# A change to a kernel

A Trainium2 kernel in raw Bass. Each change is traced through the code before it is run; then its result is given, and at the end why.

## The inputs

From the reference program:

~~~python
kernel_name = 'mk_perceiver_d2_seqx_r2_dd84e4'
~~~

The reference program's inputs, by name, type and shape:

~~~text
x: float32 [1, 512, 512]
ctx_1024: float32 [1, 8192, 512]
pos_BxS2: int32 [1, 8192]
mask_Bx1xSxS2_ik1: int32 [1, 1, 512, 8192]
L0_xattn_Wv: float32 [32, 32]
L0_xattn_Wk: float32 [32, 32]
L0_xattn_Wq: float32 [32, 32]
L0_xattn_Wo: float32 [512, 512]
L0_xattn_bo: float32 [512]
L0_attn_in_proj_w: float32 [512, 2048]
L0_attn_conv_w: float32 [1024, 4]
L0_attn_conv_b: float32 [1024]
L0_attn_x_proj_w: float32 [1024, 64]
L0_attn_dt_proj_w: float32 [32, 1024]
L0_attn_dt_proj_b: float32 [1024]
L0_attn_A_log: float32 [1024, 16]
L0_attn_D: float32 [1024]
L0_attn_out_proj_w: float32 [1024, 512]
L0_attn_ln_g: float32 [512]
L0_attn_ln_b: float32 [512]
L0_ffn_gate_w: float32 [8, 512]
L0_ffn_gate_bias: float32 [8]
L0_ffn_Wu: float32 [8, 2048, 512]
L0_ffn_bu: float32 [8, 2048]
L0_ffn_Wd: float32 [8, 512, 2048]
L0_ffn_bd: float32 [8, 512]
L0_ffn_sWu: float32 [2048, 512]
L0_ffn_sbu: float32 [2048]
L0_ffn_sWd: float32 [512, 2048]
L0_ffn_sbd: float32 [512]
L1_xattn_Wq: float32 [512, 512]
L1_xattn_Wk: float32 [512, 512]
L1_xattn_Wv: float32 [512, 512]
L1_xattn_Wo: float32 [512, 512]
L1_xattn_bo: float32 [512]
L1_attn_slope_rate: float32 [8, 1, 1]
L1_attn_qkvu_w: float32 [2048, 512]
L1_attn_qkvu_b: float32 [2048]
L1_attn_out_w: float32 [512, 512]
L1_attn_out_b: float32 [512]
L1_attn_theta: float32 [8, 1, 64]
L1_ffn_w_qkv: float32 [512, 1536]
L1_ffn_w_o: float32 [512, 512]
L1_ffn_g1: float32 [512]
L1_ffn_b1: float32 [512]
L1_ffn_wg: float32 [512, 8]
L1_ffn_w1: float32 [8, 512, 2048]
L1_ffn_bb1: float32 [8, 2048]
L1_ffn_w2: float32 [8, 2048, 512]
L1_ffn_bb2: float32 [8, 512]
L1_ffn_g2: float32 [512]
L1_ffn_b2: float32 [512]
~~~

## The kernel

This version passes the check below. Parts that the changes do not touch are left out, as marked.

~~~python
from contextlib import ExitStack
import concourse.bass as bass
from concourse import mybir
F32 = mybir.dt.float32
F32R = mybir.dt.float32r
BF16 = mybir.dt.bfloat16
F8 = mybir.dt.float8e4
I32 = mybir.dt.int32
ALU = mybir.AluOpType
ACT = mybir.ActivationFunctionType
AXIS_X = mybir.AxisListType.X
P = 128
T = 512
D = 512
S2 = 8192
TT = T // P
DT = D // P
H = 16
DH = D // H
E = 8
# ... lines 21 to 30 left out
NST = 16
DTR = 32
GT = DIN // P
NH = 4
LH = 8
LD = D // LH
FU = 4
NU = FF // (FU * P)
# ... lines 39 to 43 left out
        self.ctx = ctx
        self.live, self.old, self.cleared = [], [], []
        self.ntmp = 0
        self.ident = self.sbuf(ctx, "ident", [P, P], F32)
        self.ident_big = self.sbuf(ctx, "ident_big", [P, P], BF16)
        self.ones = self.sbuf(ctx, "ones", [P, P], F32)
        self.x = self.sbuf(ctx, "x", [P, TT, D], F32)
        self.xnT = self.sbuf(ctx, "xnT", [P, DT, T], F32)
        self.psum = ctx.enter_context(nc.psum_tensor("psum", [P, 8, 512], F32))
    def bank(self, n):
        return self.psum[:, n, :]
    def sbuf(self, ctx, name, shape, dt):
        self.ntmp += 1
        return ctx.enter_context(self.nc.sbuf_tensor(f"{name}_{self.ntmp}", shape, dt))
    def sem(self, name, keep=False):
        self.ntmp += 1
        s = self.nc.alloc_semaphore(name=f"{name}_{self.ntmp}")
        if not keep:
            self.live.append(s)
        return s
# ... lines 64 to 73 left out
def matmuls(e, out, terms, start=True, stop=True):
    ins = None
    for n, (lhsT, rhs) in enumerate(terms):
        ins = e.matmul(out, lhsT, rhs, start=start and n == 0, stop=stop and n == len(terms) - 1)
    return ins
# ... lines 79 to 81 left out
    s_x, s_zero = k.sem("s_x_loaded"), k.sem("s_ident_cleared")
    with k.nc.Block() as block:
        @block.sync
        def _(e):
            e.dma_start(k.x[:], k.i["x"].rearrange("o (i p) d -> p (o i) d", p=P)).then_inc(s_x, 16)
            e.wait_ge(s_x, 16)
            k.clear_old(e)
# ... lines 89 to 107 left out
        self.s_root = k.sem("s_ln_root")
        self.s_scaled = k.sem("s_ln_scaled")
        self.s_rec = k.sem("s_ln_rec")
        self.s_rows = k.sem("s_ln_rows")
# ... lines 112 to 121 left out
    def act_root(self, a):
        a.wait_ge(self.s_var, 1)
        a.activation(self.rstd[:], self.rstd[:], ACT.Sqrt).then_inc(self.s_root, 1)
# ... lines 125 to 151 left out
    def dve_turned(self, v, dst, gain=None):
# ... lines 153 to 175 left out
        norm = Norm(k, ctx)
# ... lines 177 to 182 left out
        s_out = [k.sem("s_k1v1_stored") for _ in range(2)]
        s_cxhi, s_cxlo, s_mask = k.sem("s_cx_hi"), k.sem("s_cx_lo"), k.sem("s_mask_k")
        s_kmm, s_khi, s_klo = k.sem("s_k_mm"), k.sem("s_k_hi"), k.sem("s_k_lo")
        s_vmm, s_vcp = k.sem("s_v_mm"), k.sem("s_v_copied")
# ... lines 187 to 271 left out
            def _(e):
                e.memset(m4[:], 0.0).then_inc(s_clear, 1)
# ... lines 274 to 354 left out
        self.part = [k.sbuf(ctx, f"q_{n}", [P, DT, T], F32R) for n in ("hi", "lo")]
        self.s_mm, self.s_hi, self.s_lo = k.sem("s_q_mm"), k.sem("s_q_hi"), k.sem("s_q_lo")
        self.s_out = k.sem("s_q_stored")
# ... lines 358 to 395 left out
    s_v = [k.sem("s_v") for _ in range(2)]
# ... lines 397 to 407 left out
    s_maskq, s_proj, s_xadd = k.sem("s_mask_q_done"), k.sem("s_proj"), k.sem("s_x_added")
# ... lines 409 to 575 left out
            def head_rows(h):
                g = slice(DH * (h % 4), DH * (h % 4) + DH)
                e.wait_ge(s_head, h + 1)
                e.activation(attT[g, h // 4, :], misc[0:DH, :], ACT.Copy).then_inc(s_att, 1)
                if h % 4 == 0 and h > 0:
                    e.wait_ge(s_rec, 2 * (h // 4))
                e.activation(den4[g, :], misc[DH:2 * DH, :], ACT.Copy).then_inc(s_att, 1)
# ... lines 583 to 736 left out
                    def _(e):
                        q.sp(e)
                        k.clear_old(e)
                    @block.tensor
                    def _(e):
                        q.pe(e, lambda c: [(m4[:], k.xnT[:, c, :])])
                    @block.scalar
                    def _(e):
                        q.act(e)
                    @block.vector
                    def _(e):
                        q.dve(e)
# ... lines 749 to 771 left out
                    def _(e):
                        e.dma_start(wq3[:], k.i["L1_xattn_WqT3"].rearrange("(k p) (h n) -> p k h n", p=P, n=QROWS)
                                    ).then_inc(s_wq3, 16)
                        e.dma_start(x_rows, k.x[:]).then_inc(s_kept, 16)
                        q.sp(e)
                        e.wait_ge(s_kept, 16)
                        k.clear_old(e)
# ... lines 779 to 788 left out
                    def _(e):
                        norm.act_root(e)
                        e.wait_ge(s_wq3, 16)
                        for c in range(DT):
                            e.activation(wq[:, c, :].rearrange("p (h n) -> p h n", n=DH), wq3[:, c, :, 0:DH], ACT.Copy
                                         ).then_inc(s_wq, 1)
                        q.act(e)
                    @block.tensor
                    def _(e):
                        norm.pe_turn(e, xn)
                        e.wait_ge(s_wq, DT)
                        e.wait_ge(norm.s_xT, DT)
                        q.pe(e, lambda c: [(wq[:, d, c * P:(c + 1) * P], k.xnT[:, d, :]) for d in range(DT)])
# ... lines 802 to 811 left out
        xn = k.sbuf(ctx, "xn", [P, TT, D], F32)
# ... lines 813 to 817 left out
        first, second = Norm(k, ctx), Norm(k, ctx)
        s_w = [k.sem("s_in_proj") for _ in range(DT)]
        s_c, s_pad = k.sem("s_cols"), k.sem("s_padded")
        s_whi, s_wlo, s_wlo3 = k.sem("s_w_hi"), k.sem("s_w_lo"), k.sem("s_w_lo_last")
        s_xhi, s_xlo = k.sem("s_x_hi"), k.sem("s_x_lo")
        s_proj, s_taken, s_conv, s_silu = k.sem("s_proj"), k.sem("s_u_taken"), k.sem("s_conv"), k.sem("s_silu")
# ... lines 824 to 836 left out
            def _(e):
                for c in range(DT - 1):
                    e.wait_ge(s_whi, c + 1)
                    e.tensor_tensor(w_part[1][:, c, :], w[:, c, :], w_part[0][:, c, :].bitcast(F32), ALU.subtract
                                    ).then_inc(s_wlo, 1)
                for b in range(3):
                    e.memset(up[b][:, 0:PAD], 0.0).then_inc(s_pad, 1)
# ... lines 844 to 925 left out
        s_w = k.sem("s_scanw")
# ... lines 927 to 931 left out
            def _(e):
                e.dma_start(xp[:], k.i["L0_attn_x_proj_w"].rearrange("(k p) n -> p k n", p=P)).then_inc(s_w, 16)
                e.dma_start(dtw[:], k.i["L0_attn_dt_proj_w"]).then_inc(s_w, 16)
                e.dma_start(dtb[:], k.i["L0_attn_dt_proj_bC"]).then_inc(s_w, 16)
                e.dma_start(dcol[:], k.i["L0_attn_DC"]).then_inc(s_w, 16)
                e.dma_start(a[:], k.i["L0_attn_A_log"].rearrange("(k p) n -> p k n", p=P)).then_inc(s_w, 16)
                k.clear_old(e)
# ... lines 939 to 999 left out
    last = GT * NST
# ... lines 1001 to 1004 left out
        s_h, s_c, s_sum, s_y, s_z = k.sem("s_states"), k.sem("s_c_states"), k.sem("s_y_sum"), k.sem("s_y"), k.sem("s_yz")
# ... lines 1006 to 1015 left out
            def _(e):
                e.dma_start(k.xnT[:], out_w[:, 0:DT, :]).then_inc(s_half, 16)
                k.clear_old(e)
            @block.scalar
            def _(e):
                for n in range(last):
                    if n >= n_da:
                        e.wait_ge(s_h, n - n_da + 1)
                    m, st = divmod(n, NST)
                    e.activation(da(n), delta[:, m, :], ACT.Exp, scale=a[:, m, st:st + 1]).then_inc(s_da, 1)
            @block.gpsimd
            def _(e):
                for step in range(GT * per):
                    m, g = divmod(step, per)
                    if step >= n_db:
                        e.wait_ge(s_sum, NH * (step - n_db + 1))
                    e.tensor_tensor(db[step % n_db][:], du[:, m, :].unsqueeze(1).to_broadcast([P, NH, T]),
                                    bc[0][:, g * NH:(g + 1) * NH, :], ALU.mult).then_inc(s_db, 1)
# ... lines 1034 to 1060 left out
            def _(e):
                for n in range(last):
                    m, st = divmod(n, NST)
                    if st == 0 and m >= 2:
                        e.wait_ge(s_y, m - 1)
                    e.wait_ge(s_c, n + 1)
                    e.matmul(y(m), k.ident[:], db_of(n), start=st == 0, stop=st == NST - 1).then_inc(s_sum, 1)
# ... lines 1068 to 1089 left out
                def _(e):
                    e.dma_start(w[:], out_w[:, DT:, :]).then_inc(s_w, 16)
                    k.clear_old(e)
                @block.tensor
                def _(e):
                    e.wait_ge(s_half, 16)
                    e.wait_ge(s_w, 16)
                    for i in range(TT):
                        rows = slice(i * P, (i + 1) * P)
                        matmuls(e, k.bank(i), [(zs[:, c, rows], k.xnT[:, c, :]) for c in range(DT)] +
                                [(zs[:, c, rows], w[:, c - DT, :]) for c in range(DT, GT)]).then_inc(s_mm, 1)
                @block.vector
                def _(e):
                    for i in range(TT):
                        e.wait_ge(s_mm, i + 1)
                        e.tensor_tensor(k.x[:, i, :], k.x[:, i, :], k.bank(i), ALU.add).then_inc(s_x, 1)
# ... lines 1106 to 1108 left out
GRP = 4
# ... lines 1110 to 1131 left out
        self.k, self.to, self.w_gate, self.bias_row, self.softmax = k, routes, w_gate, bias_row, softmax
        self.s = k.sbuf(tmp, "scores", [P, TT, E], F32)
        self.before = k.sbuf(tmp, "before", [P, E, E], F32)
# ... lines 1135 to 1146 left out
        self.first = k.sbuf(tmp, "spill_first", [P, E], F32)
        self.spread = k.sbuf(tmp, "spread", [P, E, E], F32)
        self.at = k.sbuf(tmp, "slot_of_expert", [P, TT, E], F32)
# ... lines 1150 to 1169 left out
        g.affine_select(out=self.before[:], in_=self.before[:], compare_op=ALU.is_gt, fill=0.0, base=0,
                        pattern=[[1, E], [-1, E]], channel_multiplier=0).then_inc(self.s_const, 1)
        g.affine_select(out=self.tri[:], in_=self.tri[:], compare_op=ALU.is_gt, fill=0.0, base=0,
                        pattern=[[1, P]], channel_multiplier=-1).then_inc(self.s_const, 1)
# ... lines 1174 to 1181 left out
        both = self.sel[2]
# ... lines 1183 to 1316 left out
        self.part = [k.sbuf(tmp, f"up_bias_{n}", [P, P], F32R) for n in ("hi", "lo")]
        self.down_part = [k.sbuf(tmp, f"down_bias_{n}", [E, D], F32R) for n in ("hi", "lo")]
        self.s_mm, self.s_hi, self.s_lo = k.sem("s_bias_mm"), k.sem("s_bias_hi"), k.sem("s_bias_lo")
        self.s_out = k.sem("s_bias_stored")
# ... lines 1321 to 1342 left out
        self.src, self.part = src, part
# ... lines 1344 to 1352 left out
def sparse_experts(k, ctx, rows, route, bias, up_w, down_w, func, acc, pick, spare):
# ... lines 1354 to 1379 left out
    with nc.Block() as block:
# ... lines 1381 to 1535 left out
        def _(e):
# ... lines 1537 to 1569 left out
            for s in range(UNITS + 1):
# ... lines 1571 to 1575 left out
                g, at = divmod(s, GRP * NU)
# ... lines 1577 to 1588 left out
class SharedExpert:
    def __init__(self, k, ctx, up_w, down_w, up_b, down_b, acc, func, scale):
        self.k, self.up_w, self.down_w, self.up_b, self.down_b = k, up_w, down_w, up_b, down_b
        self.acc, self.func, self.scale = acc, func, scale
        self.last = NU * FU
        self.x_part = [k.sbuf(ctx, f"x_{n}", [P, DT, T], F32R) for n in ("hi", "lo")]
        self.raw = [[k.sbuf(ctx, f"{n}_raw", [P, FU, D], F32) for n in ("up", "down")] for _ in range(2)]
        self.part = [[[k.sbuf(ctx, f"{n}_{h}", [P, FU, D], F32R) for h in ("hi", "lo")] for n in ("up", "down")]
                     for _ in range(2)]
# ... lines 1598 to 1657 left out
    def pe_down(self, e, s):
# ... lines 1659 to 1663 left out
        for i in range(TT):
# ... lines 1665 to 1667 left out
            ins = matmuls(e, self.k.bank(i), [(self.h_part[r][a][:, cols], self.part[b][1][c][:, j, :])
# ... lines 1669 to 1694 left out
def l0_experts(k):
    with ExitStack() as outer:
        xn = k.sbuf(outer, "xn", [P, TT, D], F32)
        x_part = [k.sbuf(outer, f"x_rows_{n}", [P, TT, D], F32R) for n in ("hi", "lo")]
        to = Routes(k, outer)
        with ExitStack() as ctx:
# ... lines 1701 to 1708 left out
            bias = BiasRows(k, ctx, cols, down_b)
            rows = Rows(k, xn, x_part)
            ex = SharedExpert(k, ctx, k.i["L0_ffn_sWu"], k.i["L0_ffn_sWd"], up_b, shared_b[:], k.x, ACT.Gelu, 0.1)
            s_w = k.sem("s_moe0")
            with k.nc.Block() as block:
                @block.sync
                def _(e):
                    e.dma_start(up_b[:], k.i["L0_ffn_sbuC"]).then_inc(s_w, 16)
                    e.dma_start(cols[:], k.i["L0_ffn_buC"]).then_inc(s_w, 16)
                    e.dma_start(down_b[:], k.i["L0_ffn_bd"]).then_inc(s_w, 16)
                    e.dma_start(shared_b[:], k.i["L0_ffn_sbd"].rearrange("(o n) -> o n", o=1)).then_inc(s_w, 16)
                    e.dma_start(gw[:], k.i["L0_ffn_gate_wT"].rearrange("(k p) n -> p k n", p=P)).then_inc(s_w, 16)
                    e.dma_start(gb[:], k.i["L0_ffn_gate_bias"].rearrange("(o n) -> o n", o=1)).then_inc(s_w, 16)
# ... lines 1722 to 1725 left out
                def _(e):
                    route.pool(e)
                @block.tensor
                def _(e):
# ... lines 1730 to 1737 left out
                    e.wait_ge(s_w, 96)
# ... lines 1739 to 1741 left out
                def _(e):
# ... lines 1743 to 1752 left out
                    e.wait_ge(s_w, 96)
                    ex.act(e, also)
                @block.vector
                def _(e):
# ... lines 1757 to 1766 left out
                    norm.dve_rows(e, xn, k.x)
                    norm.dve_turned(e, k.xnT)
                    ex.dve_first_split(e)
                    ex.dve_x(e)
                    ex.dve(e, also)
            k.block_over()
        with ExitStack() as ctx:
            pick = k.sbuf(ctx, "pick", [P, TT, GRP * P], F32R)
            sparse_experts(k, ctx, rows, to, bias, k.i["L0_ffn_Wu"], k.i["L0_ffn_Wd"], ACT.Gelu, k.x, pick[:],
                           k.xnT)
PI = 3.141592653589793
MAGIC = 12582912.0
C1 = 6.28125
C2 = 0.0019350051879882812
C3 = 2 * PI - C1 - C2
# ... lines 1782 to 2001 stand in the diff
def causal_projections(k, ctx, xn, v, stack, causal, loads):
    nc, i = k.nc, k.i
    with ExitStack() as tmp:
        w = k.sbuf(tmp, "w_qkv", [P, DT, 3 * D], F32)
        qT = k.sbuf(tmp, "qT", [P, DT, T], F32)
        kT = k.sbuf(tmp, "kT", [P, DT, T], F32)
        part = [k.sbuf(tmp, n, [P, DT, T], F32R) for n in ("part_hi", "part_lo")]
        norm = Norm(k, tmp)
        s_w, s_causal, s_stack = k.sem("s_ffnw"), k.sem("s_causal"), k.sem("s_stack")
        s_qkmm, s_qkcp, s_vmm, s_vcp = k.sem("s_qk_mm"), k.sem("s_qk_copied"), k.sem("s_v_mm"), k.sem("s_v_copied")
        s_hi, s_lo = k.sem("s_part_hi"), k.sem("s_part_lo")
        with nc.Block() as block:
            @block.sync
            def _(e):
                e.dma_start(w[:], i["L1_ffn_w_qkv"].rearrange("(k p) n -> p k n", p=P)).then_inc(s_w, 16)
                for dst, src, sem in loads:
                    e.dma_start(dst, src).then_inc(sem, 16)
                for n in range(2):
                    e.wait_ge(s_lo, n + 1)
                    for r, lo in enumerate(((0, 1, 0), (0, 0, 1))[n]):
                        for g in range(4):
                            e.dma_start(stack[n][r * DH:(r + 1) * DH, g, :, :].bitcast(F32),
                                        part[lo][g * DH:(g + 1) * DH, :, :].bitcast(F32)).then_inc(s_stack, 16)
# ... lines 2025 to 2027 left out
            def _(e):
                e.memset(causal[:], 0.0).then_inc(s_causal, 1)
                e.wait_ge(s_causal, 1)
                e.affine_select(out=causal[:], in_=causal[:], compare_op=ALU.is_ge, fill=NEG_BIG, base=(TT - 1) * P,
                                pattern=[[-1, (TT - 1) * P + T]], channel_multiplier=1)
            @block.tensor
            def _(e):
                norm.pe_turn(e, xn)
                e.wait_ge(norm.s_xT, DT)
                e.wait_ge(s_w, 16)
                for n in range(2 * DT):
# ... lines 2039 to 2041 left out
                    matmuls(e, k.bank(2 + n % 2), [(w[:, c, cols], k.xnT[:, c, :]) for c in range(DT)]
                            ).then_inc(s_qkmm, 1)
                for m in range(TT):
# ... lines 2045 to 2048 left out
                    matmuls(e, k.bank(2 + m % 2), [(k.xnT[:, c, m * P:(m + 1) * P], w[:, c, 2 * D:]) for c in range(DT)]
                            ).then_inc(s_vmm, 1)
            @block.scalar
            def _(e):
                norm.act_root(e)
                for n in range(2 * DT):
                    e.wait_ge(s_qkmm, n + 1)
                    e.activation((qT, kT)[n // DT][:, n % DT, :], k.bank(2 + n % 2), ACT.Copy).then_inc(s_qkcp, 1)
                for m in range(TT):
                    e.wait_ge(s_vmm, m + 1)
                    e.activation(v[:, m, :], k.bank(2 + m % 2), ACT.Copy).then_inc(s_vcp, 1)
# ... lines 2060 to 2072 left out
def causal_heads(k, ctx, v, stack, causal):
# ... lines 2074 to 2080 left out
    s_val, s_att = k.sem("s_values"), k.sem("s_att")
    scale = DH ** -0.5
# ... lines 2083 to 2086 left out
    with nc.Block() as block:
        @block.sync
        def _(e):
            k.clear_old(e)
        @block.tensor
        def _(e):
# ... lines 2093 to 2099 left out
            def turn(n):
# ... lines 2101 to 2104 left out
                for m in range(i + 1):
                    ins = e.transpose(k.bank(3 + n % 3)[:, m * P:(m + 1) * P], s_sb[n % NS][:, m * P:(m + 1) * P],
                                      k.ident[:])
                ins.then_inc(s_turn, 1)
            def values(n):
# ... lines 2110 to 2115 left out
                for m in range(i + 1):
                    for g in range(NG):
                        ins = e.matmul(out[g * DH:(g + 1) * DH, :], v[:, m, (h + g) * DH:(h + g + 1) * DH],
# ... lines 2119 to 2177 left out
def causal_to_routes(k, hh, gain2, x_part, to):
    nc, i = k.nc, k.i
    with ExitStack() as outer:
# ... lines 2181 to 2183 left out
        xn = k.sbuf(outer, "xn", [P, TT, D], F32)
# ... lines 2185 to 2199 left out
        with ExitStack() as ctx:
            norm = Norm(k, ctx)
            route = Router(k, ctx, to, gw, None, True)
            bias = BiasRows(k, ctx, cols, down_b)
            rows = Rows(k, hh, x_part)
            s_proj, s_o, s_xb = k.sem("s_o_mm"), k.sem("s_o_added"), k.sem("s_x_plus_b2")
            with nc.Block() as block:
                @block.sync
                def _(e):
                    bias.sp(e)
                    k.clear_old(e)
                @block.gpsimd
                def _(e):
                    route.pool(e)
# ... lines 2214 to 2226 left out
                def _(e):
                    e.wait_ge(s_small, 7 * 16)
                    bias.act(e)
                    norm.act_root(e)
                    e.wait_ge(norm.s_rows, TT)
                    rows.act(e)
                    route.act(e)
# ... lines 2234 to 2251 left out
def l1_ffn(k):
    nc, i = k.nc, k.i
    with ExitStack() as outer:
# ... lines 2255 to 2257 left out
        to = Routes(k, outer)
        rows, bias = causal_to_routes(k, hh, gain2, x_part, to)
# ... lines 2260 to 2263 left out
        last = Norm(k, outer)
        s_out = [k.sem("s_out") for _ in range(TT)]
        with nc.Block() as block:
            @block.vector
            def _(e):
                last.dve_variance(e, hh)
                last.dve_rows_gained(e, k.x, hh, gain2[:], lambda m: k.x[:, m, :])
            @block.scalar
            def _(e):
                last.act_root(e)
            @block.sync
            def _(e):
                rows = k.out.rearrange("o (i p) d -> p (o i) d", p=P)
                for m in range(TT):
                    e.wait_ge(last.s_rows, m + 1)
                    e.dma_start(rows[:, m, :], k.x[:, m, :]).then_inc(s_out[m], 16)
                for m in range(TT):
                    e.wait_ge(s_out[m], 16)
# ... lines 2282 to 2290 left out
def _laid_out(inputs):
    import numpy as np
    a = {k: np.asarray(v) for k, v in inputs.items()}
    def columns(v):
        return v.reshape(-1, P).T
# ... lines 2296 to 2302 left out
    ctx = a["ctx_1024"][0]
    mask = a["mask_Bx1xSxS2_ik1"][0, 0]
    d = {"x": a["x"], "ctxT": ctx.T, "mask": mask, "maskT": mask.T,
         "ctx_heads": ctx.reshape(KT, P, H, DH).transpose(2, 1, 0, 3).reshape(H, P, KT * DH)}
    for k in ("L0_xattn_Wq", "L0_xattn_Wk", "L0_xattn_bo", "L0_attn_in_proj_w", "L0_attn_conv_w",
              "L0_attn_x_proj_w", "L0_attn_dt_proj_w", "L0_attn_A_log", "L0_attn_out_proj_w", "L0_ffn_bd",
              "L0_ffn_sbd", "L0_ffn_gate_bias", "L1_xattn_bo", "L1_attn_slope_rate", "L1_attn_out_b",
# ... lines 2310 to 2315 left out
    for k in ("L0_attn_ln_g", "L0_attn_ln_b", "L0_attn_conv_b", "L0_attn_dt_proj_b", "L0_attn_D"):
        d[k + "C"] = columns(a[k])
    d["L0_ffn_buC"] = columns(a["L0_ffn_bu"].reshape(-1))
    d["L0_ffn_sbuC"] = columns(a["L0_ffn_sbu"])
    d["L1_ffn_bb1C"] = columns(a["L1_ffn_bb1"].reshape(-1))
    d["L1_xattn_WqT3"] = np.tile(a["L1_xattn_Wq"].T.reshape(D, H, 1, DH), (1, 1, 3, 1)).reshape(D, H * QROWS)
    d["L0_ffn_Wu"] = up(a["L0_ffn_Wu"].transpose(0, 2, 1))
    d["L0_ffn_sWu"] = up(a["L0_ffn_sWu"].T[None])[0]
    d["L0_ffn_Wd"] = down(a["L0_ffn_Wd"].transpose(0, 2, 1))
    d["L0_ffn_sWd"] = down(a["L0_ffn_sWd"].T[None])[0]
    d["L1_ffn_w1"] = up(a["L1_ffn_w1"])
# ... lines 2327 to 2338 stand in the diff
    import concourse.bacc as bacc
    from concourse.bass_utils import run_bass_kernel_spmd
    nc = bacc.Bacc("TRN2", target_bir_lowering=False, num_devices=1)
    arrays, aps = {}, {}
    for name, value in _laid_out(inputs).items():
        value = np.ascontiguousarray(value)
        arrays["in_" + name] = value
        aps[name] = nc.dram_tensor("in_" + name, value.shape, mybir.dt.from_np(value.dtype),
                                   kind="ExternalInput").ap()
    out = nc.dram_tensor("out_x", (1, T, D), F32, kind="ExternalOutput").ap()
# ... lines 2349 to 2351 left out
~~~

## The check

Each version is built for the chip and then run in the instruction-level simulator with its race detector on. The run must end, and the outputs must be finite and agree with the reference within bounds. A version can fail by a data race, a semaphore race, a deadlock, NaN or inf, wrong values, a read of memory that it has not written, or a refusal by the build. The simulator fills memory that was never written with NaN and refuses most reads of bytes that still belong to an earlier tile.

## Change 1, to the kernel above

~~~diff
--- before.py
+++ after.py
@@ -1782,220 +1782,305 @@
 def l1_linear(k):
     nc, i = k.nc, k.i
     with ExitStack() as ctx:
-        w = {n: k.sbuf(ctx, f"w_{n}", [P, DT, c], F32)
-             for n, c in (("q", LH * P), ("k", LH * P), ("v", D), ("u", D), ("o", D))}
-        tab = k.sbuf(ctx, "cos_sin", [P, LH, T], F32)
-        qk = [k.sbuf(ctx, "qk_cat", [P, T], F32) for _ in range(4)]
-        theta = k.sbuf(ctx, "theta", [P, LH], F32)
-        shift = k.sbuf(ctx, "shift", [P, 1], F32)
-        bqk = k.sbuf(ctx, "b_qk", [P, 2, LH], F32)
+        w = {n: k.sbuf(ctx, f"w_{n}", [P, DT, D], F32) for n in "qkuvo"}
+        tab = k.sbuf(ctx, "cos_sin", [P, 2, DT, T], F32)
+        turns = k.sbuf(ctx, "turns", [P, DT, T], F32)
+        q, kk = [k.sbuf(ctx, f"{n}_cos_sin", [P, 2, DT, T], F32) for n in "qk"]
+        theta, slope_c = [k.sbuf(ctx, n, [P, DT], F32) for n in ("theta", "slope_column")]
+        bqk = k.sbuf(ctx, "b_qk", [P, 2, DT], F32)
         bu = k.sbuf(ctx, "b_u", [P, DT], F32)
-        bv = k.sbuf(ctx, "b_v", [1, D], F32)
-        bo = k.sbuf(ctx, "b_o", [1, D], F32)
+        bv, bo = [k.sbuf(ctx, n, [P, D], F32) for n in ("b_v", "b_o")]
         slope = k.sbuf(ctx, "slope", [P, LH], F32)
         v = k.sbuf(ctx, "v", [P, TT, D], F32)
         uT = k.sbuf(ctx, "uT", [P, DT, T], F32)
-        oT = k.sbuf(ctx, "oT", [P, DT, T], F32)
-        tril = k.sbuf(ctx, "tril", [P, TT, T], F32)
+        tril = k.sbuf(ctx, "tril", [P, P], F32)
         idx = k.sbuf(ctx, "idx", [P, T], F32)
-        turns = k.sbuf(ctx, "turns", [P, T], F32)
-        frac = k.sbuf(ctx, "turn_shift", [P, 1], F32)
-        e_sb = [k.sbuf(ctx, "energy", [P, T], F32) for _ in range(3)]
-        mh = [k.sbuf(ctx, "decay", [P, TT, T], F32) for _ in range(2)]
-        xn = k.sbuf(ctx, "xn", [P, TT, D], F32)
+        decay = k.sbuf(ctx, "decay", [P, LH, P], F32)
+        block = k.sbuf(ctx, "head_blocks", [P, P], F32)
+        kt = [k.sbuf(ctx, "k_rows", [P, 2, TT, P], F32) for _ in range(2)]
+        e_sb = [k.sbuf(ctx, "energy", [P, 2, T], F32) for _ in range(2)]
+        kv = k.sbuf(ctx, "kv", [P, 2, TT, P], F32)
+        part = k.sbuf(ctx, "kv_sums", [P, 3, 2, P], F32)
+        state = [k.sbuf(ctx, "state", [P, 2, TT, P], F32) for _ in range(2)]
+        rs = k.sbuf(ctx, "rs", [P, TT], F32)
+        xn = k.sbuf(ctx, "xn_then_gated", [P, TT, D], F32)
+        gated, sq = xn, turns
         norm = Norm(k, ctx)
         s_c = k.sem("s_linc")
-        s_w = {n: k.sem("s_linw_" + n) for n in "uvqko"}
-        s_tril, s_idx, s_shift = k.sem("s_tril"), k.sem("s_idx"), k.sem("s_shift")
+        s_w = {n: k.sem("s_linw_" + n) for n in w}
+        s_tril, s_idx, s_block, s_xb = k.sem("s_tril"), k.sem("s_idx"), k.sem("s_head_blocks"), k.sem("s_x_plus_b")
         s_umm, s_u, s_vmm, s_v = k.sem("s_u_mm"), k.sem("s_u"), k.sem("s_v_mm"), k.sem("s_v")
-        s_ang, s_tab = k.sem("s_angle"), k.sem("s_tab")
-        s_qkmm, s_qksilu, s_qk = k.sem("s_qk_mm"), k.sem("s_qk_silu"), k.sem("s_qk")
-        s_decay, s_emm, s_e, s_val, s_o = (k.sem("s_decay"), k.sem("s_energy_mm"), k.sem("s_energy"),
-                                           k.sem("s_value_mm"), k.sem("s_oT"))
-        s_sq, s_sqmm, s_rs, s_root, s_ou = (k.sem("s_sq"), k.sem("s_sq_mm"), k.sem("s_rs"), k.sem("s_rs_root"),
-                                            k.sem("s_ou"))
-        s_out, s_x = k.sem("s_out_mm"), k.sem("s_x_added")
-        sq, rs = e_sb[0], e_sb[1]
-        def head_rows(h):
-            return slice(LD * (h % 2), LD * (h % 2) + LD)
-        with nc.Block() as block:
-            @block.sync
-            def _(e):
-                e.dma_start(theta[:], i["L1_attn_theta2"]).then_inc(s_c, 16)
-                e.dma_start(bqk[:, 0, :], i["L1_attn_b_q2"]).then_inc(s_c, 16)
-                e.dma_start(bqk[:, 1, :], i["L1_attn_b_k2"]).then_inc(s_c, 16)
+        s_base, s_ang, s_tab, s_decay = k.sem("s_base_angle"), k.sem("s_angle"), k.sem("s_tab"), k.sem("s_decay")
+        s_qkmm, s_silu, s_qk = k.sem("s_qk_mm"), k.sem("s_qk_silu"), k.sem("s_qk")
+        s_tmm, s_kt, s_kvmm, s_kv, s_state = (k.sem("s_k_turned"), k.sem("s_k_rows"), k.sem("s_kv_mm"), k.sem("s_kv"),
+                                              k.sem("s_state"))
+        s_emm, s_e = [k.sem("s_energy_mm") for _ in range(2)], k.sem("s_energy")
+        s_omm, s_o, s_sq, s_ss, s_rs, s_root = (k.sem("s_out_mm"), k.sem("s_gated"), k.sem("s_sq"), k.sem("s_sq_sum"),
+                                                k.sem("s_rs"), k.sem("s_rs_root"))
+        s_proj, s_x = k.sem("s_proj"), k.sem("s_x_added")
+        n_c = 8 * 16
+        def chunk(n):
+            return slice(n * P, (n + 1) * P)
+        def head(ab):
+            return slice(ab * LD, (ab + 1) * LD)
+        def by_chunk(ap):
+            return ap.rearrange("p (j n) -> p j n", n=P)
+        with nc.Block() as blk:
+            @blk.sync
+            def _(e):
+                e.dma_start(theta[:], i["L1_attn_thetaC"]).then_inc(s_c, 16)
+                e.dma_start(bqk[:, 0, :], i["L1_attn_b_qC"]).then_inc(s_c, 16)
+                e.dma_start(bqk[:, 1, :], i["L1_attn_b_kC"]).then_inc(s_c, 16)
                 e.dma_start(bu[:], i["L1_attn_b_uC"]).then_inc(s_c, 16)
-                e.dma_start(bv[:], i["L1_attn_b_v"]).then_inc(s_c, 16)
-                e.dma_start(bo[:], i["L1_attn_out_b"].rearrange("(o n) -> o n", o=1)).then_inc(s_c, 16)
+                e.dma_start(slope_c[:], i["L1_attn_slopeC"]).then_inc(s_c, 16)
                 e.dma_start(slope[:], i["L1_attn_slope_rate"].rearrange("h a b -> (h a b)").partition_broadcast(P)
                             ).then_inc(s_c, 16)
-                for n, key in (("u", "w_uT"), ("v", "w_vT"), ("q", "w_qT2"), ("k", "w_kT2"), ("o", "out_wT")):
+                e.dma_start(bv[:], i["L1_attn_b_v"].partition_broadcast(P)).then_inc(s_c, 16)
+                e.dma_start(bo[:], i["L1_attn_out_b"].partition_broadcast(P)).then_inc(s_c, 16)
+                for n, key in (("q", "w_qT"), ("k", "w_kT"), ("u", "w_uT"), ("v", "w_vT"), ("o", "out_wT")):
                     e.dma_start(w[n][:], i["L1_attn_" + key].rearrange("(k p) n -> p k n", p=P)).then_inc(s_w[n], 16)
                 k.clear_old(e)
-            @block.gpsimd
-            def _(e):
+            @blk.gpsimd
+            def _(e):
+                e.iota(idx[:], [[1, T]], base=0, channel_multiplier=0, allow_small_or_imprecise_dtypes=True
+                       ).then_inc(s_idx, 1)
                 e.memset(tril[:], 1.0).then_inc(s_tril, 1)
                 e.wait_ge(s_tril, 1)
+                e.affine_select(out=tril[:], in_=tril[:], compare_op=ALU.is_ge, fill=0.0, base=0, pattern=[[1, P]],
+                                channel_multiplier=-1).then_inc(s_tril, 1)
+                e.memset(block[:], 0.0).then_inc(s_block, 1)
+                for ab in range(2):
+                    e.wait_ge(s_block, ab + 1)
+                    e.memset(block[head(ab), head(ab)], 1.0).then_inc(s_block, 1)
+                e.wait_ge(norm.s_rows, TT)
+                e.wait_ge(s_c, n_c)
+                e.wait_ge(s_block, 3)
                 for m in range(TT):
-                    e.affine_select(out=tril[:, m, :], in_=tril[:, m, :], compare_op=ALU.is_ge, fill=0.0, base=-m * P,
-                                    pattern=[[1, T]], channel_multiplier=-1).then_inc(s_tril, 1)
-                e.iota(idx[:], [[1, T]], base=0, channel_multiplier=0, allow_small_or_imprecise_dtypes=True
-                       ).then_inc(s_idx, 1)
-                e.wait_ge(s_idx, 1)
-                e.memset(shift[0:LD, :], PI / 2).then_inc(s_shift, 1)
-                e.wait_ge(s_shift, 1)
-                e.memset(shift[LD:, :], 0.0).then_inc(s_shift, 1)
-            @block.tensor
-            def _(e):
-                def project(h):
-                    for n, name in enumerate("qk"):
-                        if h > 0:
-                            e.wait_ge(s_qksilu, 2 * (h - 1) + n + 1)
+                    if m > 0:
+                        e.wait_ge(s_xb, m)
+                    e.tensor_tensor(k.x[:, m, :], k.x[:, m, :], bo[:], ALU.add).then_inc(s_xb, 1)
+            @blk.tensor
+            def _(e):
+                def turn_keys(c):
+                    for n in range(2):
+                        if n == 0:
+                            e.wait_ge(s_qk, 4 * c + 2)
+                        if c > 0:
+                            e.wait_ge(s_kt, 2 * (c - 1) + n + 1)
                         else:
                             e.wait_ge(s_v, TT - 1 + n)
-                        matmuls(e, k.bank(n), [(w[name][:, c, h * P:(h + 1) * P], k.xnT[:, c, :]) for c in range(DT)]
-                                ).then_inc(s_qkmm, 1)
-                def value(h, m):
-                    n = TT * h + m
-                    e.wait_ge(s_e, n + 1)
-                    if h >= 4 and h % 2 == 0 and m == 0:
-                        e.wait_ge(s_o, h - 2)
-                    e.matmul(k.bank(6 + (h // 2) % 2)[head_rows(h), :], v[:, m, h * LD:(h + 1) * LD], e_sb[n % 3][:],
-                             start=m == 0, stop=m == TT - 1, skip_group_check=True).then_inc(s_val, 1)
+                        for j in range(TT):
+                            ins = e.transpose(k.bank(n)[:, chunk(j)], kk[:, n, c, chunk(j)], k.ident[:])
+                        ins.then_inc(s_tmm, 1)
+                def energy(c):
+                    e.wait_ge(s_qk, 4 * c + 4)
+                    if c > 0:
+                        e.wait_ge(s_e, 2 * c)
+                    for j in range(TT):
+                        for n in range(2):
+                            for ab in range(2):
+                                ins = e.matmul(k.bank(2 + ab)[:, chunk(j)], kk[head(ab), n, c, chunk(j)],
+                                               q[head(ab), n, c, chunk(j)], start=n == 0, stop=n == 1)
+                                if j == TT - 1 and n == 1:
+                                    ins.then_inc(s_emm[ab], 1)
+                def keys_values(c):
+                    e.wait_ge(s_kt, 2 * c + 2)
+                    for n in range(2):
+                        if c > 0:
+                            e.wait_ge(s_kv, 2 * (c - 1) + n + 1)
+                        for j in range(TT):
+                            ins = e.matmul(k.bank(4 + n)[:, chunk(j)], kt[c % 2][:, n, j, :], v[:, j, chunk(c)],
+                                           start=True, stop=True)
+                        ins.then_inc(s_kvmm, 1)
+                def output(c):
+                    e.wait_ge(s_state, 7 * (c + 1))
+                    e.wait_ge(s_e, 2 * c + 2)
+                    if c >= 2:
+                        e.wait_ge(s_o, c - 1)
+                        e.wait_ge(s_sq, c - 1)
+                    out = k.bank(6 + c % 2)
+                    for j in range(TT):
+                        for n in range(2):
+                            e.matmul(out[:, chunk(j)], state[c % 2][:, n, j, :], q[:, n, c, chunk(j)], start=n == 0,
+                                     stop=False, skip_group_check=True)
+                        for ab in range(2):
+                            ins = e.matmul(out[head(ab), chunk(j)], v[:, j, c * P + ab * LD:c * P + ab * LD + LD],
+                                           e_sb[c % 2][:, ab, chunk(j)], start=False, stop=True, skip_group_check=True)
+                    ins.then_inc(s_omm, 1)
                 norm.pe_turn(e, xn)
                 e.wait_ge(norm.s_xT, DT)
+                for c in range(DT):
+                    for n, name in enumerate("qk"):
+                        e.wait_ge(s_w[name], 16)
+                        if c > 0:
+                            e.wait_ge(s_silu, 2 * (c - 1) + n + 1)
+                        matmuls(e, k.bank(n), [(w[name][:, d, chunk(c)], k.xnT[:, d, :]) for d in range(DT)]
+                                ).then_inc(s_qkmm, 1)
                 e.wait_ge(s_w["u"], 16)
                 for m in range(DT):
-                    if m >= 2:
+                    if m < 2:
+                        e.wait_ge(s_silu, 2 * DT - 1 + m)
+                    else:
                         e.wait_ge(s_u, m - 1)
-                    matmuls(e, k.bank(m % 2), [(w["u"][:, c, m * P:(m + 1) * P], k.xnT[:, c, :]) for c in range(DT)]
+                    matmuls(e, k.bank(m % 2), [(w["u"][:, d, chunk(m)], k.xnT[:, d, :]) for d in range(DT)]
                             ).then_inc(s_umm, 1)
                 e.wait_ge(s_w["v"], 16)
-                e.wait_ge(s_c, 112)
                 for m in range(TT):
                     if m < 2:
                         e.wait_ge(s_u, DT - 1 + m)
                     else:
                         e.wait_ge(s_v, m - 1)
-                    matmuls(e, k.bank(m % 2), [(k.xnT[:, c, m * P:(m + 1) * P], w["v"][:, c, :]) for c in range(DT)] +
-                            [(k.ones[0:1, :], bv[:])]).then_inc(s_vmm, 1)
-                e.wait_ge(s_w["q"], 16)
-                e.wait_ge(s_w["k"], 16)
-                project(0)
+                    matmuls(e, k.bank(m % 2), [(k.xnT[:, d, chunk(m)], w["v"][:, d, :]) for d in range(DT)]
+                            ).then_inc(s_vmm, 1)
+                energy(0)
+                turn_keys(0)
+                for c in range(DT):
+                    if c + 1 < DT:
+                        turn_keys(c + 1)
+                    keys_values(c)
+                    if c + 1 < DT:
+                        energy(c + 1)
+                    output(c)
+                e.wait_ge(s_sq, DT)
+                for m in range(TT):
+                    ins = matmuls(e, k.bank(2)[:, m:m + 1], [(sq[:, c, chunk(m)], k.ones[:, 0:1]) for c in range(DT)])
+                ins.then_inc(s_ss, 1)
+                e.wait_ge(s_w["o"], 16)
+                e.wait_ge(s_o, DT)
+                for m in range(TT):
+                    matmuls(e, k.bank((0, 1, 4, 5)[m]), [(gated[:, c, chunk(m)], w["o"][:, c, :]) for c in range(DT)]
+                            ).then_inc(s_proj, 1)
+            @blk.scalar
+            def _(e):
+                norm.act_root(e)
+                e.wait_ge(s_c, n_c)
+                e.activation(slope_c[:], slope_c[:], ACT.Exp).then_inc(s_decay, 1)
+                e.wait_ge(s_tril, 2)
                 for h in range(LH):
-                    if h + 1 < LH:
-                        project(h + 1)
-                    e.wait_ge(s_qk, 2 * h + 2)
-                    for m in range(TT):
-                        if h > 0:
-                            e.wait_ge(s_e, TT * (h - 1) + m + 1)
-                        e.matmul(k.bank(2 + m), qk[2 * (h % 2) + 1][:, m * P:(m + 1) * P], qk[2 * (h % 2)][:],
-                                 start=True, stop=True).then_inc(s_emm, 1)
-                        if m > 0:
-                            value(h, m - 1)
-                    value(h, TT - 1)
-                for m in range(DT):
-                    e.wait_ge(s_sq, m + 1)
-                    e.matmul(k.bank(0), k.ones[:], sq[:], start=m == 0, stop=m == DT - 1).then_inc(s_sqmm, 1)
-                e.wait_ge(s_w["o"], 16)
-                e.wait_ge(s_ou, 2 * DT)
-                for m in range(TT):
-                    matmuls(e, k.bank(2 + m), [(oT[:, c, m * P:(m + 1) * P], w["o"][:, c, :]) for c in range(DT)] +
-                            [(k.ones[0:1, :], bo[:])]).then_inc(s_out, 1)
-            @block.scalar
-            def _(e):
-                def project(h):
-                    for n in range(2):
-                        e.wait_ge(s_qkmm, 2 * h + n + 1)
-                        if h >= 2:
-                            e.wait_ge(s_emm, TT * (h - 1))
-                        e.activation(qk[2 * (h % 2) + n][:], k.bank(n), ACT.Silu, bias=bqk[:, n, h:h + 1]
-                                     ).then_inc(s_qksilu, 1)
-                    if h == 0:
-                        e.wait_ge(s_tril, TT + 1)
-                    if h >= 2:
-                        e.wait_ge(s_e, TT * (h - 1))
-                    e.activation(mh[h % 2][:], tril[:], ACT.Exp, scale=slope[:, h:h + 1]).then_inc(s_decay, 1)
-                norm.act_root(e)
-                e.wait_ge(s_c, 112)
+                    e.activation(decay[:, h, :], tril[:], ACT.Exp, scale=slope[:, h:h + 1]).then_inc(s_decay, 1)
+                for c in range(DT):
+                    for n, dst in enumerate((q, kk)):
+                        e.wait_ge(s_qkmm, 2 * c + n + 1)
+                        e.activation(dst[:, 0, c, :], k.bank(n), ACT.Silu, bias=bqk[:, n, c:c + 1]).then_inc(s_silu, 1)
+                for n in range(2):
+                    e.wait_ge(s_ang, 8 * (n + 1))
+                    e.activation(tab[:, n, :, :], tab[:, n, :, :], ACT.Sin).then_inc(s_tab, 1)
                 for m in range(DT):
                     e.wait_ge(s_umm, m + 1)
                     e.activation(uT[:, m, :], k.bank(m % 2), ACT.Identity, bias=bu[:, m:m + 1]).then_inc(s_u, 1)
-                for m in range(TT):
-                    e.wait_ge(s_vmm, m + 1)
-                    e.activation(v[:, m, :], k.bank(m % 2), ACT.Copy).then_inc(s_v, 1)
-                for h in range(LH):
-                    e.wait_ge(s_ang, 9 * (h + 1))
-                    e.activation(tab[:, h, :], tab[:, h, :], ACT.Sin).then_inc(s_tab, 1)
-                for h in range(LH):
-                    project(h)
+                def key_rows(c):
+                    for n in range(2):
+                        e.wait_ge(s_tmm, 2 * c + n + 1)
+                        if c >= 2:
+                            e.wait_ge(s_kvmm, 2 * (c - 1))
+                        e.activation(kt[c % 2][:, n, :, :], by_chunk(k.bank(n)), ACT.Copy).then_inc(s_kt, 1)
+                key_rows(0)
+                for c in range(DT):
+                    if c + 1 < DT:
+                        key_rows(c + 1)
+                    e.wait_ge(s_omm, c + 1)
+                    e.activation(sq[:, c, :], k.bank(6 + c % 2), ACT.Square).then_inc(s_sq, 1)
                 e.wait_ge(s_rs, 1)
                 e.activation(rs[:], rs[:], ACT.Sqrt).then_inc(s_root, 1)
-            @block.vector
-            def _(e):
-                def project(h):
+            @blk.vector
+            def _(e):
+                def tables():
+                    base = tab[:, 1, :, :]
+                    for c in range(DT):
+                        e.tensor_scalar(tab[:, 1, c, :], idx[:], theta[:, c:c + 1], None, ALU.mult).then_inc(s_base, 1)
+                    e.wait_ge(s_base, DT)
+                    for n, shift in enumerate((PI / 2, 0.0)):
+                        ang = tab[:, n, :, :]
+                        at = 8 * n
+                        if n > 0:
+                            e.wait_ge(s_ang, at)
+                        e.tensor_scalar(turns[:], base, 1 / (2 * PI), shift / (2 * PI), ALU.mult, ALU.add
+                                        ).then_inc(s_ang, 1)
+                        e.wait_ge(s_ang, at + 1)
+                        e.tensor_scalar(turns[:], turns[:], MAGIC, None, ALU.add).then_inc(s_ang, 1)
+                        e.wait_ge(s_ang, at + 2)
+                        e.tensor_scalar(turns[:], turns[:], MAGIC, None, ALU.subtract).then_inc(s_ang, 1)
+                        for m, c in enumerate((C1, C2, C3)):
+                            e.wait_ge(s_ang, at + 3 + m)
+                            e.scalar_tensor_tensor(out=ang, in0=turns[:], scalar=-c, in1=base if m == 0 else ang,
+                                                   op0=ALU.mult, op1=ALU.add).then_inc(s_ang, 1)
+                        e.wait_ge(s_ang, at + 6)
+                        e.tensor_scalar(ang, ang, shift, PI, ALU.add, ALU.min).then_inc(s_ang, 1)
+                        e.wait_ge(s_ang, at + 7)
+                        e.tensor_scalar(ang, ang, -PI, None, ALU.max).then_inc(s_ang, 1)
+                def turned(c):
+                    for m, buf in enumerate((kk, q)):
+                        e.wait_ge(s_silu, 2 * c + 2 - m)
+                        e.tensor_tensor(buf[:, 1, c, :], buf[:, 0, c, :], tab[:, 1, c, :], ALU.mult).then_inc(s_qk, 1)
+                        e.wait_ge(s_qk, 4 * c + 2 * m + 1)
+                        e.tensor_tensor(buf[:, 0, c, :], buf[:, 0, c, :], tab[:, 0, c, :], ALU.mult).then_inc(s_qk, 1)
+                def weigh(c):
+                    for ab in range(2):
+                        e.wait_ge(s_emm[ab], c + 1)
+                        if c >= 2 and ab == 0:
+                            e.wait_ge(s_omm, c - 1)
+                        e.tensor_tensor(by_chunk(e_sb[c % 2][:, ab, :]), by_chunk(k.bank(2 + ab)),
+                                        decay[:, 2 * c + ab, :].unsqueeze(1).to_broadcast([P, TT, P]), ALU.mult
+                                        ).then_inc(s_e, 1)
+                def states(c):
                     for n in range(2):
-                        buf = qk[2 * (h % 2) + n]
-                        e.wait_ge(s_qksilu, 2 * h + n + 1)
-                        e.tensor_tensor(buf[:], buf[:], tab[:, h, :], ALU.mult).then_inc(s_qk, 1)
+                        e.wait_ge(s_kvmm, 2 * c + n + 1)
+                        if c > 0:
+                            e.wait_ge(s_state, 7 * c)
+                        e.tensor_tensor(kv[:, n, :, :], by_chunk(k.bank(4 + n)),
+                                        block[:].unsqueeze(1).to_broadcast([P, TT, P]), ALU.mult).then_inc(s_kv, 1)
+                    ex = slope_c[:, c:c + 1]
+                    first, last, three = (part[:, n, :, :] for n in range(3))
+                    kv0, kv1, kv2, kv3 = (kv[:, :, j, :] for j in range(TT))
+                    to = [state[c % 2][:, :, j, :] for j in range(TT)]
+                    e.wait_ge(s_kv, 2 * c + 2)
+                    if c >= 2:
+                        e.wait_ge(s_omm, c - 1)
+                    e.tensor_tensor(first, kv0, kv1, ALU.add).then_inc(s_state, 1)
+                    e.tensor_tensor(last, kv2, kv3, ALU.add).then_inc(s_state, 1)
+                    e.wait_ge(s_state, 7 * c + 2)
+                    e.tensor_tensor(three, first, kv2, ALU.add).then_inc(s_state, 1)
+                    e.tensor_tensor(to[0], last, kv1, ALU.add).then_inc(s_state, 1)
+                    e.scalar_tensor_tensor(out=to[1], in0=kv0, scalar=ex, in1=last, op0=ALU.mult, op1=ALU.add
+                                           ).then_inc(s_state, 1)
+                    e.scalar_tensor_tensor(out=to[2], in0=first, scalar=ex, in1=kv3, op0=ALU.mult, op1=ALU.add
+                                           ).then_inc(s_state, 1)
+                    e.wait_ge(s_state, 7 * c + 3)
+                    e.tensor_scalar(to[3], three, ex, None, ALU.mult).then_inc(s_state, 1)
                 norm.dve_variance(e, k.x)
                 norm.dve_rows(e, xn, k.x)
                 norm.dve_turned(e, k.xnT)
-                e.wait_ge(s_shift, 2)
-                e.tensor_scalar(frac[:], shift[:], 1 / (2 * PI), None, ALU.mult).then_inc(s_shift, 1)
-                e.wait_ge(s_shift, 3)
                 e.wait_ge(s_idx, 1)
-                e.wait_ge(s_c, 112)
-                for h in range(LH):
-                    ang = tab[:, h, :]
-                    at = 9 * h
-                    e.tensor_scalar(ang, idx[:], theta[:, h:h + 1], None, ALU.mult).then_inc(s_ang, 1)
-                    e.wait_ge(s_ang, at + 1)
-                    e.tensor_scalar(turns[:], ang, 1 / (2 * PI), frac[:], ALU.mult, ALU.add).then_inc(s_ang, 1)
-                    e.wait_ge(s_ang, at + 2)
-                    e.tensor_scalar(turns[:], turns[:], MAGIC, None, ALU.add).then_inc(s_ang, 1)
-                    e.wait_ge(s_ang, at + 3)
-                    e.tensor_scalar(turns[:], turns[:], MAGIC, None, ALU.subtract).then_inc(s_ang, 1)
-                    for n, c in enumerate((C1, C2, C3)):
-                        e.wait_ge(s_ang, at + 4 + n)
-                        e.scalar_tensor_tensor(out=ang, in0=turns[:], scalar=-c, in1=ang, op0=ALU.mult, op1=ALU.add
-                                               ).then_inc(s_ang, 1)
-                    e.wait_ge(s_ang, at + 7)
-                    e.tensor_scalar(ang, ang, shift[:], PI, ALU.add, ALU.min).then_inc(s_ang, 1)
-                    e.wait_ge(s_ang, at + 8)
-                    e.tensor_scalar(ang, ang, -PI, None, ALU.max).then_inc(s_ang, 1)
-                e.wait_ge(s_tab, LH)
-                e.wait_ge(s_u, DT)
-                project(0)
-                for h in range(LH):
-                    if h + 1 < LH:
-                        project(h + 1)
-                    e.wait_ge(s_decay, h + 1)
-                    for m in range(TT):
-                        n = TT * h + m
-                        e.wait_ge(s_emm, n + 1)
-                        if n >= 3:
-                            e.wait_ge(s_val, n - 2)
-                        e.tensor_tensor(e_sb[n % 3][:], k.bank(2 + m), mh[h % 2][:, m, :], ALU.mult).then_inc(s_e, 1)
-                    e.wait_ge(s_val, TT * (h + 1))
-                    e.tensor_copy(oT[head_rows(h), h // 2, :], k.bank(6 + (h // 2) % 2)[head_rows(h), :]).then_inc(s_o, 1)
-                e.wait_ge(s_o, LH)
-                for m in range(DT):
-                    if m > 0:
-                        e.wait_ge(s_sqmm, m)
-                    e.tensor_tensor(sq[:], oT[:, m, :], oT[:, m, :], ALU.mult).then_inc(s_sq, 1)
-                e.wait_ge(s_sqmm, DT)
-                e.tensor_scalar(rs[:], k.bank(0), 1.0 / D, 1e-6, ALU.mult, ALU.add).then_inc(s_rs, 1)
+                e.wait_ge(s_c, n_c)
+                tables()
+                e.wait_ge(s_tab, 2)
+                turned(0)
+                turned(1)
+                for m in range(TT):
+                    e.wait_ge(s_vmm, m + 1)
+                    e.tensor_tensor(v[:, m, :], k.bank(m % 2), bv[:], ALU.add).then_inc(s_v, 1)
+                e.wait_ge(s_decay, 1 + LH)
+                e.wait_ge(s_block, 3)
+                weigh(0)
+                for c in range(DT):
+                    if c + 2 < DT:
+                        turned(c + 2)
+                    states(c)
+                    if c + 1 < DT:
+                        weigh(c + 1)
+                    e.wait_ge(s_omm, c + 1)
+                    e.wait_ge(s_u, DT)
+                    e.tensor_tensor(gated[:, c, :], k.bank(6 + c % 2), uT[:, c, :], ALU.mult).then_inc(s_o, 1)
+                e.wait_ge(s_ss, 1)
+                e.tensor_scalar(rs[:], k.bank(2)[:, 0:TT], 1.0 / D, 1e-6, ALU.mult, ALU.add).then_inc(s_rs, 1)
                 e.wait_ge(s_root, 1)
                 e.reciprocal(rs[:], rs[:]).then_inc(s_rs, 1)
                 e.wait_ge(s_rs, 2)
-                for m in range(DT):
-                    e.tensor_tensor(oT[:, m, :], oT[:, m, :], rs[:], ALU.mult).then_inc(s_ou, 1)
-                    e.wait_ge(s_ou, 2 * m + 1)
-                    e.tensor_tensor(oT[:, m, :], oT[:, m, :], uT[:, m, :], ALU.mult).then_inc(s_ou, 1)
                 for m in range(TT):
-                    e.wait_ge(s_out, m + 1)
-                    e.tensor_tensor(k.x[:, m, :], k.x[:, m, :], k.bank(2 + m), ALU.add).then_inc(s_x, 1)
+                    e.wait_ge(s_proj, m + 1)
+                    e.wait_ge(s_xb, TT)
+                    e.scalar_tensor_tensor(out=k.x[:, m, :], in0=k.bank((0, 1, 4, 5)[m]), scalar=rs[:, m:m + 1],
+                                           in1=k.x[:, m, :], op0=ALU.mult, op1=ALU.add).then_inc(s_x, 1)
         k.block_over()
 NG = 4
 NS, NB = 5, NG + 3
@@ -2327,12 +2412,13 @@
     d["L1_ffn_w2"] = down(a["L1_ffn_w2"])
     w = a["L1_attn_qkvu_w"].reshape(4, D, D)
     b = a["L1_attn_qkvu_b"].reshape(4, D)
-    for n, k in ((0, "q"), (1, "k")):
-        d[f"L1_attn_w_{k}T2"] = np.tile(w[n].T.reshape(D, LH, 1, LD), (1, 1, 2, 1)).reshape(D, LH * P)
-        d[f"L1_attn_b_{k}2"] = np.tile(b[n].reshape(LH, LD), (1, 2)).T
-    d["L1_attn_w_vT"], d["L1_attn_w_uT"] = w[2].T, w[3].T
-    d["L1_attn_b_v"], d["L1_attn_b_uC"] = b[2:3], columns(b[3])
-    d["L1_attn_theta2"] = np.tile(a["L1_attn_theta"].reshape(LH, LD), (1, 2)).T
+    for n, k in enumerate("qkvu"):
+        d[f"L1_attn_w_{k}T"] = w[n].T
+    for n, k in ((0, "q"), (1, "k"), (3, "u")):
+        d[f"L1_attn_b_{k}C"] = columns(b[n])
+    d["L1_attn_b_v"] = b[2]
+    d["L1_attn_thetaC"] = columns(a["L1_attn_theta"].reshape(-1))
+    d["L1_attn_slopeC"] = columns(np.repeat(a["L1_attn_slope_rate"].reshape(-1), LD))
     return d
 def kernel(**inputs):
     import numpy as np
~~~

### Trace

1. Hunks in order.
   - Buffers: all five weights become [P,4,512]. `tab` becomes [P,2,4,512] and `turns` [P,4,512]. `q`/`kk`, `decay`, `block`, `kt`, `kv`, `part` and `state` are new, and `e_sb` becomes two of [P,2,512]. `rs` shrinks to [P,4], `gated` aliases `xn` and `sq` aliases `turns`.
   - Semaphores: a new set, with `n_c` = 128.
   - Sync: eight constant loads and five weights.
   - Pool: `idx`, `tril`, `block`, and `bo` added into `k.x`.
   - PE: banks 0/1 serve projections and key turns, 2/3 energies, 4/5 key-value products, 6/7 outputs. Bank 2 then takes the square sums, and 0,1,4,5 the projection.
   - ACT and DVE: matching rewrites.
   - Host: untiled weights, column biases, `thetaC`, `slopeC`.

2. Space. Weights take 40960 bytes, `tab` 16384, `turns` 8192, `q`+`kk` 32768 and `bv`+`bo` 4096. `v`+`uT` take 16384, and `tril`, `idx`, `decay`, `block` 7168. `kt` and `e_sb` take 16384, `kv` 4096, `part` 3072, `state` 8192 and `xn` 8192. That is about 166 KB, plus 17664 bytes of globals. Norm is left out, but roughly 29 KB remain below 208 KiB.

3. Host names. The loader reads `w_qT`, `w_kT`, `w_uT`, `w_vT`, `b_qC`, `b_kC`, `b_uC`, `thetaC` and `slopeC`, and all are written. `"qkvu"` gives u index 3 and v index 2, as before. `b_v` is now 1-D for `partition_broadcast`. `s_c` gets 8 increments of 16, matching 128. The tensor called `block` does not collide, because the context is now `blk`.

4. Is the math equal? The old weight is exp(slope·tril): e^slope for a key at or before the query, 1 otherwise. For query chunk j the state must be ex·(earlier kv) + later kv.
   - `to[0]` = kv2+kv3+kv1.
   - `to[1]` = ex·kv0+(kv2+kv3).
   - `to[2]` = ex·(kv0+kv1)+kv3.
   - `to[3]` = ex·(kv0+kv1+kv2).
   
   All four agree. Within a chunk, `decay` uses t-p>=0, which matches the old mask. `ex` sits on key-feature partitions, and `np.repeat(..., LD)` in columns gives head 2c+p//64. `block` removes cross-head products. The RMS factor is per token, so applying it after the output projection is equivalent, and `bo` is added outside it, as before.

5. Angles. `base` is `tab[:,1]`, written four times, then `wait_ge(s_base, DT)`. For n=0, `s_ang` runs 1 to 8 with a wait before each dependent step. For n=1, `wait_ge(s_ang, 8)` precedes the rewrite of `turns`, and the run ends at 16. ACT's Sin waits for 8 and touches `tab[:,0]`, while DVE works on `tab[:,1]`. The second Sin waits for 16. No overlap.

6. Projection banks. At c=0 the banks are free after `norm.s_xT`; later trips wait `s_silu` 2(c-1)+n+1. The u products wait 7 and 8, then `s_u` m-1. The v products wait `s_u` 3 and 4, then `s_v` 1 and 2. `turn_keys(0)` waits `s_v` 3 and 4, exactly the last readers of banks 0 and 1.

7. `turned(c)`: kk yields 4c+1 and 4c+2, q yields 4c+3 and 4c+4, with a wait between the read of slot 0 and its overwrite. `turn_keys` waits 4c+2 and `energy` 4c+4. Both are the right counts.

8. Can the pipeline lock?
   - Trip 0: PE turns keys 1 (`s_qk` 6, given before DVE's v loop), does keys_values(0) (`s_kt` 2), then energy(1) (`s_qk` 8, `s_e` 2), then output(0) (`s_state` 7). DVE does turned(2), states(0), weigh(1), then waits `s_omm` 1. ACT does key_rows(1), then waits `s_omm` 1. Everything DVE needs before that wait precedes output(0) on PE.
   - Trip 2: turn_keys(3) waits `s_kt` 5,6; DVE states(2) waits `s_omm` 1; weigh(3) waits `s_omm` 2; output(2) waits `s_o` 1 and `s_sq` 1. All come from earlier trips.
   - Trip 3: output waits `s_state` 28, `s_e` 8, `s_o` 2 and `s_sq` 2. Reachable.

9. Reuse of `kt`: c>=2 waits `s_kvmm` 2(c-1), which is keys_values(c-2). `kv` and `part` wait `s_state` 7c. `state` and `e_sb` wait `s_omm` c-1, which is output(c-2). Inside `states`, 7c+2 covers `first` and `last`, and 7c+3 is `three`, the next DVE increment in a FIFO queue. Sound.

10. PSUM groups. In `energy`, each head has its own bank, so the two row tiles never share one; both n terms of a chunk finish before the next start. In `output`, `start=n == 0` clears the bank's bits, but chunk j-1 is already complete. The value matmuls use start=False on columns whose bits n=0 has just set, at output partitions 0 or 64. The sums hold.

11. Do DVE and ACT touch bank 6+c%2 together? ACT has `e.wait_ge(s_omm, c + 1)` then Square of the bank. DVE has the same wait then `e.tensor_tensor(gated[:, c, :], k.bank(6 + c % 2), ...)`. Nothing orders the two, and after output(0) both are probably idle, so the reads overlap. The Trainium skill's PSUM page says that even two reads of one bank and quadrant by different engines collide on the chip. As a memory race it is read against read, with no bytes changing; whether the simulator flags it cannot be seen from the code. This stays open. Against the next PE write, both `s_o` and `s_sq` are awaited.

12. Aliases. `sq` over `turns`: ACT passed `s_ang` 16, after the last use of `turns`. `gated` over `xn`: PE's turns of `xn` precede `s_xT` and the later products DVE has awaited. Both are closed.

13. Tail. Bank 2 was last read by weigh(3), covered by `s_e` 8. Banks 0/1 were read by key_rows(3), covered by `s_kt` 8. Banks 4/5 are covered by `s_state` 28, which follows `s_kv` 8. The `rs` steps are chained through `s_rs` and `s_root`. The last DVE operation has one PSUM input, `rs` as a [P,1] scalar, and `k.x` from SBUF, which is legal.

14. Pool writes `k.x` after `norm.s_rows` reaches TT. The rows code is left out; `l1_ffn` uses the same semaphore as one count per finished row. DVE waits `s_xb` 4. Pool touches no PSUM, and its three `block` memsets are chained up to 3.

15. Weighing. Algebra, counts, reuse and space all come out right. The riskiest new access is the paired ACT/DVE read of banks 6/7. Its write side is closed by `e.wait_ge(s_o, c - 1)` with `e.wait_ge(s_sq, c - 1)`, while the read pair itself is unordered. If read pairs count as bank conflicts, the failure would be a race. The forecast is a pass, with that reservation.

Verdict before the run: it passes the check (chance of passing: 70 in 100).

### Result

The version failed with a data race.

~~~text
PsumBankConflict: PSUM bank conflict (core 0): DVE READ(psum) and the earlier Activation READ(psum) both use PSUM bank 6, partitions 0-31, and nothing orders them: the earlier instruction is Activation instruction #1856 and engine DVE is only synchronized with Activation instructions through #1853.
Prior Instruction I-37253 : ACT Activation wait:S[s_out_mm_602]>=1 out=[dt.float32@turns_536_set:[[2048, 128], [1, 512]]] in=[dt.float32@psum_set+3072:[[4096, 128], [1, 512]], 0, 1, 0] func=ActivationFunctionType.Square  update:S[s_sq_604]++1
Current Instruction I-37402 : DVE TensorTensor wait:S[s_u_584]>=4 out=[dt.float32@xn_then_gated_561_set:[[2048, 128], [1, 512]]] in=[dt.float32@psum_set+3072:[[4096, 128], [1, 512]], dt.float32@uT_547_set:[[2048, 128], [1, 512]]] op=AluOpType.mult  update:S[s_gated_603]++1
~~~

## Trying a fix

Step 11 found this fault. Activation #1856 is the Square of bank 6 and I-37402 is the DVE `gated` multiply, both for c=0. Activation's order reaches DVE only through #1853. The repair is to make one reader await the other, for banks 6 and 7 alike.

~~~diff
--- before.py
+++ after.py
@@ -2070,4 +2070,5 @@
                         weigh(c + 1)
                     e.wait_ge(s_omm, c + 1)
+                    e.wait_ge(s_sq, c + 1)
                     e.wait_ge(s_u, DT)
                     e.tensor_tensor(gated[:, c, :], k.bank(6 + c % 2), uT[:, c, :], ALU.mult).then_inc(s_o, 1)
~~~

Square c gives `s_sq` c+1, so every `gated` read now follows it. No cycle arises: before Square c, ACT needs only `turn_keys(c + 1)`, `keys_values(c - 1)` and `output(c)`, none of which needs `gated` c. Square c+2 already follows through PE's `s_o` wait. Banks 0 to 5 have ordered readers and no space is added. A later fault hidden by this stop, or one resting on left-out Norm lines, remains the main risk. Chance of passing: 85 in 100.

The patched version passed the check.

The pass confirms that ordering DVE's `gated` read after ACT's Square removes the conflict, for banks 6 and 7 alike; the patched version was not run on a chip. The order is needed, and the rest of the change stays. It gives up the overlap of the two reads of one chunk. DVE's own `e.wait_ge(s_omm, c + 1)` is now implied by the wait on `s_sq`. The printed lines show no other unordered pair of readers.

## Why change 1 failed

The deciding rule comes from the message and from the Trainium skill's PSUM page: two engines on one bank and quadrant must be ordered, reads included. A common wait on PE's `s_omm` orders each reader after PE, but neither reader after the other.

In the original `l1_linear` DVE alone read the value products in banks 6 and 7, copying them to `oT`, and squared that SBUF copy. On a chip, overlapping reads would bring an error status and mostly wrong data, by the same page.

The trace in hindsight. Step 11 found the exact pair and wrote that "Nothing orders the two", then left it open because "whether the simulator flags it cannot be seen from the code". The rule cited in the same step names two reads as a collision, which no write is needed to make. With the pair found unordered, that should have turned the forecast to a failure before the run.

Step 15 forecast a pass although it restated the unordered pair. It called the write side closed by `s_o` and `s_sq`; that is true, but in the failing version those waits order PE's next write after both reads, not one read after the other. The patched version adds the missing order between the readers.

These counts hold on recount: the listed buffers come to 165888 bytes, the `s_ang` chain ends at 16, and the `s_state` waits match their increments.

To carry over. When a change makes two engines use one PSUM bank and quadrant, look for an order between their accesses, such as a direct wait or a chain of waits through another engine. Two unordered reads by different engines are a conflict even though neither writes the bank.
